# GNN node update: per-source edge sums, three-layer MLP and normalisation

A Trainium2 kernel in raw Bass, and a series of changes to it. Each change is traced through the code, then its result is given.

The kernel sorts the edges by source in two eight-bit digit passes built on one-hot matmuls, sums edge attributes per source in columns of 125 edges, and runs a three-layer network over ND dense items and NE edge items. Every engine executes the same `walk` of steps and interleaves its pipeline work with its share of the sort, the `sums` phase and the `gather` phase. Pool gathers attributes and node rows by indirect DMA through four-slot index buffers that DVE fills; SP stashes the gathered rows in `x_rows` and later loads them back as edge items. Counting semaphores order the engines, and inside a register loop nearly every threshold grows by a multiple of the loop counter. The asserts, with `NPAY * EC` columns in the 512 of `perm_ps`, admit `EC` = 20 or 100; the numbers below are for 100, so `NE` = 25, `AT_KEYS` = 52, `AT_SUMS` = 56 and `AT_GATHER` = 80.

## The inputs

The reference program's inputs, by name, type and shape:

~~~text
x: float32 [50000, 128]
src: int32 [12500]
dst: int32 [12500]
edge_attr_128: float32 [12500, 128]
L0_gnn_W0: float32 [256, 128]
L0_gnn_b0: float32 [128]
L0_gnn_W2: float32 [128, 128]
L0_gnn_b2: float32 [128]
L0_gnn_W3: float32 [128, 128]
L0_gnn_b3: float32 [128]
~~~

## The kernel

This version passes the check below. Parts that the changes do not touch are left out, as marked.

~~~python
from contextlib import ExitStack
import concourse.bass as bass
from concourse import mybir
ALU = mybir.AluOpType
ACT = mybir.ActivationFunctionType
AX_X = mybir.AxisListType.X
F32 = mybir.dt.float32
BF16 = mybir.dt.bfloat16
I32 = mybir.dt.int32
P = 128
J = 4
EP = 125
DIG = 256
UNIT = 5
NPAY = 4
EPS = 1e-5
ROUND = 12582912.0
SKIP = 65536.0
def gnn_resnorm(nc, x, src, attr, W0, b0, W2, b2, W3, b3, key_rows, x_rows, out):
    N, F = x.shape
    E = src.shape[0]
    assert F == P and E % (EP * J) == 0 and N < DIG * DIG and N < SKIP
    EC = E // EP
    ROWS = J * P
    COLS = J * EP
    ND = -(-N // ROWS)
    NE = EC // J
    NI = ND + NE
    SLOTS = 4
    PASS = EC // UNIT
    LAG = 4
    STEPS = PASS + LAG
    HEAD = 4
    AT_PASS = (HEAD, HEAD + STEPS)
    AT_KEYS = HEAD + 2 * STEPS
    AT_SUMS = AT_KEYS + 4
    AT_GATHER = AT_SUMS + NE - 1
    KEY_PARTS = 5
    AHEAD = 2
    LOOP_GATHER = (ND - 1 - AHEAD - AT_GATHER) // 4
    MID = AT_GATHER + 4 * LOOP_GATHER
    GATHER_END = AT_GATHER + NE - 1
    AT_EDGES = -(-(ND + 5) // 4) * 4
    LOOP_EDGES = (NI - AHEAD - AT_EDGES) // 4
    STEPS_END = NI + 5
    HALF = 16
    BLOCK = P // HALF
    BLOCKS = -(-EC // BLOCK)
    assert PASS % 4 == 0 and LAG == 4 and (NE - 1) % 4 == 0 and EC % UNIT == 0 and HALF * HALF == DIG
    assert MID <= GATHER_END <= AT_EDGES and GATHER_END - NE + 1 + AHEAD < ND
    with ExitStack() as ctx:
        def sb(name, shape, dt=F32):
            return ctx.enter_context(nc.sbuf_tensor(name, shape, dt))
        def psum(name):
            return ctx.enter_context(nc.psum_tensor(name, [P, J * P], F32))
        def sem(name):
            return ctx.enter_context(nc.semaphore(name))
# ... lines 58 to 98 left out
        with ExitStack() as sorting:
            def sb_sort(name, shape, dt=F32):
                return sorting.enter_context(nc.sbuf_tensor(name, shape, dt))
# ... lines 102 to 105 left out
            col_hot = sb_sort("col_hot", [P, 4 * UNIT, EC], BF16)
            col_pay = sb_sort("col_pay", [P, 2 * UNIT, NPAY, EC], BF16)
            onehot = sb_sort("onehot", [P, 2 * UNIT, DIG], BF16)
        sumT = sb("sumT", [P, E])
        src_i = sb("src_i", [P, EC], I32)
        digit_i = sb("digit_i", [P, 2, EC], I32)
        pay = sb("pay", [P, NPAY, EC])
        pay_last = sb("pay_last", [P, UNIT])
        count_half_i = sb("count_half_i", [P, DIG], I32)
# ... lines 115 to 140 left out
        keyB = sb("keyB", [P, E])
        attr_sb = sb("attr_sb", [P, SLOTS, J, P])
        same = sb("same", [P, 2 * J, EP])
        lastT = sb("lastT", [P, EC])
        last_w = sb("last_w", [P, P])
        carry = sb("carry", [P, 2, COLS])
        attr_idx = sb("attr_idx", [P, SLOTS, J], I32)
        x_idx = sb("x_idx", [P, SLOTS, J], I32)
        out_idx = sb("out_idx", [P, SLOTS, J], I32)
        xg_sb = sb("xg_sb", [P, SLOTS, J * P])
        x_sb = sb("x_sb", [P, SLOTS, J * P])
        xT = sb("xT", [P, SLOTS, J * P])
        e1 = sb("e1", [P, 2, J * P])
        e2 = sb("e2", [P, 2, J * P])
        m1 = sb("m1", [P, 2, J * P])
        m2 = sb("m2", [P, 2, J * P])
        h1 = sb("h1", [P, 2, J * P])
        h2 = sb("h2", [P, 2, J * P])
        sq = sb("sq", [P, J, P])
# ... lines 160 to 166 left out
        dve_chain = sem("dve_chain")
        pool_waits = sem("pool_waits")
        sp_waits = sem("sp_waits")
        setup_mm = sem("setup_mm")
        b3_ready = sem("b3_ready")
# ... lines 172 to 192 left out
        keys_stored = sem("keys_stored")
        keyB_loaded = sem("keyB_loaded")
        index_ready = sem("index_ready")
        attr_idx_ready = sem("attr_idx_ready")
        attr_loaded = [sem(f"attr_loaded{k}") for k in range(SLOTS)]
        same_ready = sem("same_ready")
        same_free = sem("same_free")
        sum_ready = sem("sum_ready")
        last_ready = sem("last_ready")
        last_mm = sem("last_mm")
        last_w_ready = sem("last_w_ready")
        carry_ready = sem("carry_ready")
        x_loaded = [sem(f"x_loaded{k}") for k in range(SLOTS)]
        x_gathered = [sem(f"x_gathered{k}") for k in range(SLOTS)]
        x_stashed = [sem(f"x_stashed{k}") for k in range(SLOTS)]
        x_idx_ready = sem("x_idx_ready")
        xT_ps_ready = sem("xT_ps_ready")
        xT_ready = sem("xT_ready")
        l1_ready = sem("l1_ready")
        exp1_ready = sem("exp1_ready")
        min1_ready = sem("min1_ready")
        h1_ready = sem("h1_ready")
        l2_ready = sem("l2_ready")
        exp2_ready = sem("exp2_ready")
# ... lines 217 to 226 left out
        DENSE_ON = [len(range(k, ND, SLOTS)) for k in range(SLOTS)]
        def at_least(eng, semaphore, const, reg=0):
            if isinstance(reg, int):
                if const + reg > 0:
                    eng.wait_ge(semaphore, const + reg)
            else:
                assert const >= 0, const
                eng.wait_ge(semaphore, reg + const)
        def carried_at_least(eng, carrier, semaphore, const, reg=0):
            at_least(eng, semaphore, const, reg)
            if not isinstance(reg, int):
                eng.sem_inc(carrier, 1)
        def cut(ap, const, reg, size):
            if isinstance(reg, int):
                return ap[:, const + reg:const + reg + size]
            return ap[:, bass.ds(reg + const, size)]
        def times(reg, k):
            return reg * k
        def in_pass(batch):
            return 0 <= batch < PASS
        def in_sort(s):
            return AT_PASS[0] <= s < AT_KEYS
        def is_edge(c):
            return c >= ND
        def item_in(c):
            return 0 <= c < NI
        def cols(c):
            return COLS if is_edge(c) else ROWS
        def rows(c):
            return slice(0, EP if is_edge(c) else P)
        def none(*_):
            return []
        def walk(eng, step, hist=none, sort_batch=none, finish=none, first=none, keys=none, before_sums=none, sums=none, middle=none,
                 gather=none, after_gather=none, last=none):
            for c in range(HEAD):
                step(c, 0, 0, hist(c))
            for n in range(2):
                finish(n)
                for t in range(LAG):
                    step(AT_PASS[n] + t, 0, 0, sort_batch(n, t, 0))
                with eng.Fori(0, (PASS - LAG) // 4) as m:
                    for u in range(4):
                        t = LAG + u
                        step(AT_PASS[n] + t, m * 4, m, sort_batch(n, t, m * 4))
                for t in range(PASS, STEPS):
                    step(AT_PASS[n] + t, 0, 0, sort_batch(n, t, 0))
            finish(2)
            first()
            for c in range(AT_KEYS, AT_SUMS):
                step(c, 0, 0, keys(c - AT_KEYS))
            before_sums()
            with eng.Fori(0, (NE - 1) // 4 - 1) as m:
                for u in range(4):
                    step(AT_SUMS + u, m * 4, m, sums(u, m * 4))
            for g in range(NE - 5, NE - 1):
                step(AT_SUMS + g, 0, 0, sums(g, 0))
            middle()
            with eng.Fori(0, LOOP_GATHER) as m:
                for u in range(4):
                    step(AT_GATHER + u, m * 4, m, gather(u, m * 4))
            for c in range(MID, AT_EDGES):
                if c == GATHER_END:
                    after_gather()
                if c == ND + 5:
                    last()
                step(c, 0, 0, gather(c - AT_GATHER, 0) if c < GATHER_END else [])
            if GATHER_END == AT_EDGES:
                after_gather()
            if AT_EDGES == ND + 5:
                last()
            with eng.Fori(0, LOOP_EDGES) as m:
                for u in range(4):
                    step(AT_EDGES + u, m * 4, m, [])
            for c in range(AT_EDGES + 4 * LOOP_EDGES, STEPS_END):
                step(c, 0, 0, [])
        def run(parts, beside):
            beside = list(beside)
            for part in parts:
                part()
                if beside:
                    beside.pop(0)()
            for part in beside:
                part()
        block = ctx.enter_context(nc.Block())
        @block.sync
        def _(sp):
            sp.dma_start(src_i[0:EP, :], src.rearrange("(p c) -> p c", p=EP)).then_inc(src_loaded, 16)
            sp.dma_start(w0x[:], W0[0:P, :]).then_inc(weights_loaded, 16)
            sp.dma_start(w0e[:], W0[P:2 * P, :]).then_inc(weights_loaded, 16)
            sp.dma_start(w2[:], W2[:, :]).then_inc(weights_loaded, 16)
            sp.dma_start(w3[:], W3[:, :]).then_inc(weights_loaded, 16)
            for k, b in enumerate((b0, b2, b3)):
                sp.dma_start(b_in[:, k:k + 1], b.rearrange("(p a) -> p a", a=1)).then_inc(weights_loaded, 16)
            def rows_of(ap, c, m):
                if c == ND - 1:
                    part = ap[N - ROWS:N, :]
                elif isinstance(m, int):
                    part = ap[c * ROWS:(c + 1) * ROWS, :]
                else:
                    part = ap[bass.ds(m * (4 * ROWS) + c * ROWS, ROWS), :]
                return part.rearrange("(p j) f -> p (j f)", p=P)
            def x_rows_of(e, r):
                part = x_rows[bass.ds(r * EP + e * EP, EP), :] if not isinstance(r, int) else x_rows[e * EP:(e + 1) * EP, :]
                return part
            def stash(e, r):
                carried_at_least(sp, sp_waits, x_gathered[e % SLOTS], 64 * (e // SLOTS + 1), times(r, 64 // SLOTS))
                sp.dma_start(x_rows_of(e, r), xg_sb[0:EP, e % SLOTS, :]).then_inc(x_stashed[e % SLOTS], 16)
            def load(c, m4, m):
                k = c % SLOTS
                if not item_in(c):
                    return
                carried_at_least(sp, sp_waits, xT_ps_ready, c - SLOTS + 1, m4)
                if not is_edge(c):
                    sp.dma_start(x_sb[:, k, :], rows_of(x, c, m)).then_inc(x_loaded[k], 16)
                else:
                    e = c - ND
                    carried_at_least(sp, sp_waits, x_stashed[e % SLOTS], 16 * (e // SLOTS + 1), times(m, 16))
                    sp.dma_start(x_sb[0:EP, k, :], x_rows_of(e, m4)).then_inc(x_loaded[k], 16)
            def step(c, m4, m, beside):
                load(c + AHEAD, m4, m)
                i = c - 4
                if 0 <= i < ND:
                    carried_at_least(sp, sp_waits, o_ready, i + 1, m4)
                    if i == ND - 1:
                        sp.wait_ge(stored[(i - 1) % SLOTS], 16 * DENSE_ON[(i - 1) % SLOTS])
                    sp.dma_start(rows_of(out, i, m), o_sb[:, i % SLOTS, :]).then_inc(stored[i % SLOTS], 16)
                for part in beside:
                    part()
            for c in range(AHEAD):
                load(c, 0, 0)
            def first():
                sp.wait_ge(keyT_ready, 1)
                sp.dma_start(key_rows.rearrange("(c e) -> c e", e=EP), keyT[0:EC, :]).then_inc(keys_stored, 16)
                sp.wait_ge(keys_stored, 16)
                load_keys(0)
            def load_keys(part):
                size = E // KEY_PARTS
                sp.dma_start(keyB[:, part * size:(part + 1) * size],
                             key_rows[part * size:(part + 1) * size].rearrange("(a e) -> a e", a=1).to_broadcast([P, size]))\
                    .then_inc(keyB_loaded, 16)
            def keys(c):
                return [lambda part=part: load_keys(part) for part in (2 * c + 1, 2 * c + 2) if part < KEY_PARTS]
            walk(sp, step, first=first, keys=keys, gather=lambda e, r: [lambda: stash(e, r)], after_gather=lambda: stash(NE - 1, 0))
            for k in range(SLOTS):
                sp.wait_ge(stored[k], 16 * DENSE_ON[k])
        @block.gpsimd
        def _(pool):
            nc.gpsimd.iota(diff_i[:], pattern=[[1, P]], base=0, channel_multiplier=-1).then_inc(consts_made, 1)
            nc.gpsimd.iota(count_i[:], pattern=[[1, DIG]], base=0, channel_multiplier=0).then_inc(consts_made, 1)
            nc.gpsimd.iota(prow_i[:], pattern=[[0, 1]], base=0, channel_multiplier=1).then_inc(consts_made, 1)
            nc.gpsimd.memset(nibble_hot[:], 0.0).then_inc(tables_cleared, 1)
            pool.wait_ge(biases_ready, 1)
            def sort_batch(n, t, r):
                b = t - 3
                if not in_pass(b):
                    return []
                def one(u):
                    def do():
                        c = UNIT * b + u
                        done = n * EC + c
                        if u == 0:
                            carried_at_least(pool, pool_waits, pay_pool, done, times(r, UNIT))
                            nc.gpsimd.tensor_copy(pay_last[0:EP, :], cut(pay[0:EP, NPAY - 1, :], c, times(r, UNIT), UNIT))\
                                .then_inc(pay_last_ready, 1)
                            carried_at_least(pool, pool_waits, pay_last_ready, n * PASS + b + 1, r)
                        carried_at_least(pool, pool_waits, col_ready, done + 1, times(r, UNIT))
                        carried_at_least(pool, pool_waits, place_free, done + 1, times(r, UNIT))
                        nc.gpsimd.tensor_scalar(col_pay[0:EP, UNIT * (b % 2) + u, NPAY - 1, :],
                                                col_hot[0:EP, UNIT * (b % 4) + u, :],
                                                pay_last[0:EP, u:u + 1], None, ALU.mult).then_inc(pay_pool, 1)
                    return do
                return [one(u) for u in range(UNIT)]
            def gather_attr(g, r):
                gp = g % SLOTS
                carried_at_least(pool, pool_waits, same_free, 2 * J + J * (g - SLOTS + 1), times(r, J))
                carried_at_least(pool, pool_waits, attr_idx_ready, g + 1, r)
                for j in range(J):
                    nc.gpsimd.indirect_dma_start(
                        out=attr_sb[0:EP, gp, j, :], out_offset=None, in_=attr[:, :],
                        in_offset=bass.IndirectOffsetOnAxis(ap=attr_idx[0:EP, gp, j:j + 1], axis=0),
                    ).then_inc(attr_loaded[gp], 16)
            def gather_x(e, r):
                gp = e % SLOTS
                carried_at_least(pool, pool_waits, x_stashed[gp], 16 * (e // SLOTS), times(r, 16 // SLOTS))
                carried_at_least(pool, pool_waits, x_idx_ready, e + 1, r)
                for j in range(J):
                    nc.gpsimd.indirect_dma_start(
                        out=xg_sb[0:EP, e % SLOTS, j * P:(j + 1) * P], out_offset=None, in_=x[:, :],
                        in_offset=bass.IndirectOffsetOnAxis(ap=x_idx[0:EP, e % SLOTS, j:j + 1], axis=0),
                    ).then_inc(x_gathered[gp], 16)
            def scatter_out(c, m4, m):
                k = c % SLOTS
                e = c - ND
                carried_at_least(pool, pool_waits, o_ready, c + 1, m4)
                for j in range(J):
                    nc.gpsimd.indirect_dma_start(
                        out=out[:, :], out_offset=bass.IndirectOffsetOnAxis(ap=out_idx[0:EP, k, j:j + 1], axis=0),
                        in_=o_sb[0:EP, k, j * P:(j + 1) * P], in_offset=None,
                        bounds_check=N - 1, oob_is_err=False,
                    ).then_inc(scattered[k], 16)
            def step(c, m4, m, beside):
                for part in beside:
                    part()
                if item_in(c - 5) and is_edge(c - 5):
                    scatter_out(c - 5, m4, m)
                if item_in(c - 3):
                    i = c - 3
                    q = rows(i)
                    if in_sort(c):
                        carried_at_least(pool, pool_waits, ssq_ready, i + 1, m4)
                        nc.gpsimd.tensor_scalar(var_eps[q, i % 2, :], ssq[q, i % 2, :], EPS, None, ALU.add).then_inc(var_by_pool, 1)
                        at_least(pool, var_by_pool, i + 1 - (HEAD - 3), m4)
                    else:
                        at_least(pool, var_ready, i + 1 - (2 * STEPS if c >= AT_KEYS else 0), m4)
                    carried_at_least(pool, pool_waits, o_ready, i - 1, m4)
                    nc.gpsimd.tensor_tensor(rstd[q, i % 2, :], var_eps[q, i % 2, :], neg_half[q, :], ALU.pow)\
                        .then_inc(rstd_ready, 1)
            def finish(n):
                if n < 2:
                    pool.wait_ge(pay_ready, n + 1)
            def first():
                for g in range(3):
                    gather_attr(g, 0)
            def last():
                for k in range(SLOTS):
                    pool.wait_ge(stored[k], 16 * DENSE_ON[k])
            walk(pool, step, finish=finish, first=first, last=last,
                 sort_batch=sort_batch,
                 sums=lambda g, r: [lambda: gather_attr(g + 3, r) if g + 3 < NE else gather_x(g + 3 - NE, 0)],
                 gather=lambda e, r: [lambda: gather_x(e + 2, r)] if e + 2 < NE else [])
            for k in range(SLOTS):
                pool.wait_ge(scattered[k], 64 * len([i for i in range(ND, NI) if i % SLOTS == k]))
        @block.tensor
        def _(pe):
            T = nc.tensor
            def small_products():
                pe.sem_inc(place_free, 2 * UNIT)
                pe.sem_inc(same_free, 2 * J)
                pe.sem_inc(sum_ready, 2)
# ... lines 466 to 477 left out
            def clear(bank, first):
                return T.matmul(bank[0:EP, :], ones[0:EP, 0:EP], zeros_b[0:EP, :], start=first, stop=not first,
                                skip_group_check=True)
            def hist(c):
                n = c // 2
                bank = rank_ps[n]
                def count_blocks():
                    pe.wait_ge(nibbles_ready, n + 1)
                    for g in range(BLOCKS):
                        mm = T.matmul(bank[:, 0:P], nibble_hot[0:EP, 0, g * P:(g + 1) * P], nibble_hot[0:EP, 1, g * P:(g + 1) * P],
                                      start=(g == 0), stop=(g == BLOCKS - 1))
                    mm.then_inc(blocks_counted, 1)
                def total():
                    pe.wait_ge(digits_folded, n + 1)
                    T.matmul(bank[0:EP, 0:DIG], ones_f[:, 0:EP], digit_sum[:], start=True, stop=True).then_inc(hist_done, 1)
                return [count_blocks if c % 2 == 0 else total]
            def sort_batch(n, t, r):
                reg = times(r, UNIT)
# ... lines 496 to 505 left out
                def place(u):
                    b = t - 4
                    done = n * EC + UNIT * b + u
                    at_least(pe, pay_act, done + 1, reg)
                    at_least(pe, pay_pool, done + 1, reg)
                    T.matmul(perm_ps[0:EP, 0:NPAY * EC], row_hot[0:EP, UNIT * (b % 4) + u, :],
                             col_pay[0:EP, UNIT * (b % 2) + u, :, :].rearrange("p k c -> p (k c)"),
                             start=False, stop=False, skip_group_check=True).then_inc(place_free, 1)
                def piece(u):
                    if in_pass(t - 1):
                        rank(u)
                    if in_pass(t - 4):
                        place(u)
                return [lambda u=u: piece(u) for u in range(UNIT)]
            def finish(n):
                if n > 0:
                    clear(perm_ps, False).then_inc(permuted, 1)
                if n < 2:
                    pe.wait_ge(start_ready, 1)
                    pe.wait_ge(rank_free, n * EC + 1)
                    for bank in rank_ps:
                        for part in range(2):
                            mm = T.matmul(bank[0:EP, 0:DIG], ones[0:1, 0:EP], start_b[0:1, n, part, :],
                                          start=(part == 0), stop=False, skip_group_check=True)
                    mm.then_inc(rank_ready, 1)
                    pe.wait_ge(pay_ready, n + 1)
                    clear(perm_ps, True)
            def first():
                pe.wait_ge(key_ready, 1)
                T.matmul(rank_ps[0][0:EP, 0:EC], next_row[0:EP, 0:EP], key[0:EP, 0:EC], start=True, stop=False)
                T.matmul(rank_ps[0][0:EP, 0:EC], next_col[0:EP, 0:EP], key[0:EP, 1:EC + 1],
                         start=False, stop=True).then_inc(key_mm, 1)
                T.transpose(perm_ps[0:EC, 0:EP], key[0:EP, 0:EC], ident[0:EP, 0:EP]).then_inc(key_mm, 1)
                pe.wait_ge(index_ready, 1)
            def sums(g, r):
                def one(j):
                    def do():
                        if j == 0:
                            at_least(pe, attr_loaded[g % SLOTS], 64 * (g // SLOTS + 1), times(r, 64 // SLOTS))
                            at_least(pe, sum_ready, g + 1, r)
                        at_least(pe, same_ready, J * g + j + 1, times(r, J))
                        T.matmul(rank_ps[g % 2][:, j * EP:(j + 1) * EP], attr_sb[0:EP, g % SLOTS, j, :],
                                 same[0:EP, J * (g % 2) + j, :],
                                 start=(j == 0), stop=(j == J - 1), skip_group_check=True).then_inc(same_free, 1)
                    return do
                return [one(j) for j in range(J)]
            def middle():
                for part in sums(NE - 1, 0):
                    part()
                pe.wait_ge(last_ready, 1)
                T.matmul(perm_ps[0:EC, 0:P], lastT[:], w0e[:], start=True, stop=True).then_inc(last_mm, 1)
            def add_bias(ps, k, n, done):
                T.matmul(ps, bias_rows[0:3, k, :], ones_row[0:3, 0:n], start=False, stop=True).then_inc(done, 1)
# ... lines 559 to 575 left out
            def turn(c, m4, m):
                q = EP if is_edge(c) else P
                at_least(pe, x_loaded[c % SLOTS], 16 * (c // SLOTS + 1), times(m, 16))
                at_least(pe, xT_ready, c, m4)
# ... lines 580 to 601 left out
            def step(c, m4, m, beside):
                parts = []
                if item_in(c - 1):
                    parts.append(lambda: layer1(c - 1, m4, m))
                if item_in(c):
                    parts.append(lambda: turn(c, m4, m))
                if item_in(c - 2):
                    parts.append(lambda: layer2(c - 2, m4))
                if item_in(c - 3):
                    parts.append(lambda: layer3(c - 3, m4))
                run(parts, beside)
# ... lines 613 to 615 left out
        def _(act):
            A = nc.scalar
            def sort_batch(n, t, r):
                b = t - 3
                if not in_pass(b):
                    return []
                def one(u):
                    def do():
                        c = UNIT * b + u
                        at_least(act, col_ready, n * EC + c + 1, times(r, UNIT))
                        at_least(act, place_free, n * EC + c + 1, times(r, UNIT))
                        for k in range(NPAY - 1):
                            paid = A.activation(col_pay[0:EP, UNIT * (b % 2) + u, k, :],
                                                col_hot[0:EP, UNIT * (b % 4) + u, :], ACT.Copy,
                                                scale=cut(pay[0:EP, k, :], c, times(r, UNIT), 1))
                        paid.then_inc(pay_act, 1)
                    return do
                return [one(u) for u in range(UNIT)]
            def finish(n):
                if n < 2:
                    act.wait_ge(pay_ready, n + 1)
            def copy_sums(g, r):
                def do():
                    at_least(act, same_free, 2 * J + J * (g + 1), times(r, J))
                    A.copy(cut(sumT[:, :], COLS * g, times(r, COLS), COLS), rank_ps[g % 2][:, 0:COLS]).then_inc(sum_ready, 1)
                return [list] * (J + 1) + [do]
            def turned(c, m4):
                n = cols(c)
                at_least(act, xT_ps_ready, c + 1, m4)
                at_least(act, z_ready, c - SLOTS + 1, m4)
                A.activation(xT[:, c % SLOTS, 0:n], xT_ps[:, 0:n], ACT.Identity, bias=bias_x[:, 0:1]).then_inc(xT_ready, 1)
            def exp(c, m4, ps, ready, bias, e, free, done):
                n = cols(c)
                at_least(act, ready, c + 1, m4)
                at_least(act, free, c - 1, m4)
                A.activation(e[:, c % 2, 0:n], ps[:, 0:n], ACT.Exp, bias=bias[:, 0:1]).then_inc(done, 1)
# ... lines 652 to 660 left out
            def variance(c, m4):
                q = rows(c)
                at_least(act, ssq_ready, c + 1, m4)
                A.activation(var_eps[q, c % 2, :], ssq[q, c % 2, :], ACT.Identity, bias=eps[q, 0:1]).then_inc(var_ready, 1)
            def step(c, m4, m, beside):
                parts = []
                if item_in(c - 1):
                    parts.append(lambda: exp(c - 1, m4, l1_ps, l1_ready, minus_one if in_sort(c) else bias1, e1,
                                             h1_ready, exp1_ready))
                if item_in(c):
                    parts.append(lambda: turned(c, m4))
                if item_in(c - 2):
                    parts.append(lambda: exp(c - 2, m4, l2_ps, l2_ready, minus_one if in_sort(c) else bias2, e2,
                                             h2_ready, exp2_ready))
                if item_in(c - 3):
                    parts.append(lambda: squares(c - 3, m4))
                    if not in_sort(c):
                        parts.append(lambda: variance(c - 3, m4))
                run(parts, beside)
# ... lines 680 to 683 left out
        def _(dve):
            chain = [0]
            def link(ins):
                chain[0] += 1
                ins.then_inc(dve_chain, 1)
                dve.wait_ge(dve_chain, chain[0])
            V = nc.vector
# ... lines 691 to 720 left out
            def biases():
# ... lines 722 to 733 left out
                link(V.tensor_scalar(bias_rest[:, 1:2], bias2[:], 1.0, None, ALU.add))
                for part in range(3):
                    link(V.tensor_copy(bias_low[:], bias_rest[:]))
                    link(V.tensor_copy(bias_parts[:, :, part], bias_low[:]))
                    if part < 2:
                        link(V.tensor_tensor(bias_rest[:], bias_rest[:], bias_parts[:, :, part], ALU.subtract))
                V.memset(picked[:], 0.0).then_inc(biases_ready, 1)
                dve.wait_ge(setup_mm, 3)
                V.tensor_copy(bias_rows[0:3, 0, :], z_ps[0][0:3, 0:P])
                V.tensor_copy(bias_rows[0:3, 1, :], z_ps[1][0:3, 0:P]).then_inc(biases_ready, 1)
            def digits():
                dve.wait_ge(src_loaded, 16)
                V.tensor_scalar(digit_i[0:EP, 0, :], src_i[0:EP, :], 8, None, ALU.logical_shift_right)
                link(V.tensor_scalar(digit_i[0:EP, 1, :], src_i[0:EP, :], DIG - 1, None, ALU.bitwise_and))
                link(V.tensor_copy(pay[0:EP, 0:2, 0:EC], digit_i[0:EP, :, :]))
            def make_onehot(d, const, reg, slot):
                V.tensor_scalar(onehot[0:EP, slot, :], count[0:EP, :], cut(pay[0:EP, d, :], const, reg, 1), None,
                                ALU.is_equal).then_inc(onehot_ready, 1)
            def hist(c):
# ... lines 753 to 765 left out
                def fold():
                    dve.wait_ge(blocks_counted, n + 1)
                    link(V.tensor_tensor(block_sum[:], rank_ps[n][:, 0:P], same_block[:], ALU.mult))
                    link(V.reduce_sum(half_sum[:], block_sum[:].rearrange("p (k v) -> p v k", v=HALF), AX_X))
                    V.tensor_tensor(digit_sum[:].rearrange("p (a v) -> p a v", v=HALF),
                                    half_sum[:].rearrange("p (a v) -> p a v", a=1).to_broadcast([P, HALF, HALF]),
                                    same_half[:].rearrange("p (a v) -> p a v", v=HALF), ALU.mult).then_inc(digits_folded, 1)
                return [nibbles if c % 2 == 0 else fold]
            def starts():
                for n in range(2):
# ... lines 776 to 785 left out
            def sort_batch(n, t, r):
# ... lines 787 to 790 left out
                def digit(u):
                    if not in_pass(t):
                        return
                    c = UNIT * t + u
                    at_least(dve, rank_ready, ranked + c - 6, reg)
                    make_onehot(1 - n, c, reg, c % (2 * UNIT))
                def extract(u):
                    if not in_pass(t - 1 if u >= 0 else t - 2):
                        return
                    c = UNIT * (t - 1) + u
# ... lines 801 to 804 left out
                def quotient():
                    if not in_pass(t - 2):
                        return
                    at_least(dve, rank_free, n * EC + old + UNIT + 1, reg)
                    V.tensor_scalar(cut(quot[0:EP, :], old, reg, UNIT), cut(pos[0:EP, :], old, reg, UNIT),
                                    1.0 / EP, -(EP // 2) / EP, ALU.mult, ALU.add).then_inc(place_known, 1)
                def column():
                    if not in_pass(t - 2):
                        return
                    at_least(dve, place_known, known + 1, r3)
                    V.tensor_scalar(cut(pos_col[0:EP, :], old, reg, UNIT), cut(quot[0:EP, :], old, reg, UNIT),
                                    ROUND, ROUND, ALU.add, ALU.subtract).then_inc(place_known, 1)
                def row():
                    if not in_pass(t - 2):
                        return
                    at_least(dve, place_known, known + 2, r3)
                    V.scalar_tensor_tensor(out=cut(pos_row[0:EP, :], old, reg, UNIT), in0=cut(pos_col[0:EP, :], old, reg, UNIT),
                                           scalar=-float(EP), in1=cut(pos[0:EP, :], old, reg, UNIT),
                                           op0=ALU.mult, op1=ALU.add).then_inc(place_known, 1)
                def hots(u):
# ... lines 825 to 832 left out
                    V.tensor_scalar(col_hot[0:EP, slot, :], count[0:EP, 0:EC], cut(pos_col[0:EP, :], old + u, reg, 1), None,
                                    ALU.is_equal).then_inc(col_ready, 1)
                return [lambda: (extract(-1), digit(0), quotient(), digit(1), column()),
                        lambda: (extract(0), row(), digit(2), hots(0)),
                        lambda: (extract(1), hots(1)),
                        lambda: (extract(2), digit(3), hots(2)),
                        lambda: (extract(3), digit(4), hots(3), hots(4))]
            def finish(n):
                if n == 0:
                    starts()
                    dve.sem_inc(pay_ready, 1)
                else:
                    dve.wait_ge(permuted, n)
                    V.tensor_copy(pay[0:EP, :, 0:EC], perm_ps[0:EP, 0:NPAY * EC].rearrange("p (k c) -> p k c", k=NPAY))\
                        .then_inc(pay_ready, 1)
                dve.wait_ge(pay_ready, n + 1)
            def attr_indices(g, r):
                gp = g % SLOTS
                at_least(dve, attr_loaded[gp], 64 * (g // SLOTS), times(r, 64 // SLOTS))
                V.tensor_copy(attr_idx[0:EP, gp, :], cut(edge_i[0:EP, :], J * g, times(r, J), J)).then_inc(attr_idx_ready, 1)
            def x_indices(e, r):
                at_least(dve, x_gathered[e % SLOTS], 64 * (e // SLOTS), times(r, 64 // SLOTS))
                V.tensor_copy(x_idx[0:EP, e % SLOTS, :], cut(key_i[0:EP, :], J * e, times(r, J), J)).then_inc(x_idx_ready, 1)
            def next_indices(g, r):
                if 0 <= g < NE - SLOTS:
                    attr_indices(g + SLOTS, r)
                elif g == NE - SLOTS:
                    for e in range(3):
                        x_indices(e, 0)
            def gather(e, r):
                return [list] * 3 + [lambda: x_indices(e + 3, r)] if e + 3 < NE else []
            def first():
                V.scalar_tensor_tensor(out=edge_f[0:EP, :], in0=pay[0:EP, 2, 0:EC], scalar=float(EC),
                                       in1=pay[0:EP, 3, 0:EC], op0=ALU.mult, op1=ALU.add)
                V.scalar_tensor_tensor(out=key[0:EP, 0:EC], in0=pay[0:EP, 0, 0:EC], scalar=float(DIG),
                                       in1=pay[0:EP, 1, 0:EC], op0=ALU.mult, op1=ALU.add).then_inc(key_ready, 1)
                dve.wait_ge(key_ready, 1)
                V.tensor_copy(key_i[0:EP, :], key[0:EP, 0:EC])
                V.tensor_copy(edge_i[0:EP, :], edge_f[0:EP, :])
                dve.wait_ge(key_mm, 2)
                V.tensor_copy(keyT[0:EC, :], perm_ps[0:EC, 0:EP]).then_inc(keyT_ready, 1)
                link(V.tensor_tensor(dup[0:EP, :], key[0:EP, 0:EC], rank_ps[0][0:EP, 0:EC], ALU.is_equal))
                link(V.scalar_tensor_tensor(out=target[0:EP, :], in0=dup[0:EP, :], scalar=SKIP, in1=key[0:EP, 0:EC],
                                            op0=ALU.mult, op1=ALU.add))
                V.tensor_copy(target_i[0:EP, :], target[0:EP, :]).then_inc(index_ready, 1)
                dve.wait_ge(index_ready, 1)
                for g in range(SLOTS):
                    attr_indices(g, 0)
            def before_sums():
                dve.wait_ge(keyB_loaded, 16)
                for part in sums(-1, 0):
                    part()
            def sums(g, r):
                def one(j):
                    def do():
                        c = J * (g + 1) + j
                        if c == J * 2:
                            dve.wait_ge(keyB_loaded, 16 * KEY_PARTS)
                        at_least(dve, same_free, c + 1, times(r, J))
                        V.tensor_scalar(same[0:EP, c % (2 * J), :], cut(keyB[0:EP, :], EP * c, times(r, J * EP), EP),
                                        cut(key[0:EP, :], c, times(r, J), 1), None, ALU.is_equal).then_inc(same_ready, 1)
                    return do
                return [one(j) for j in range(J)] + [lambda: next_indices(g, r)]
            def middle():
                dve.wait_ge(sum_ready, NE + 2)
                last = sumT[:, :].rearrange("p (c e) -> p c e", e=EP)[:, :, EP - 1]
                V.tensor_copy(lastT[:], last).then_inc(last_ready, 1)
                dve.wait_ge(last_ready, 1)
                V.memset(last, 0.0)
                dve.wait_ge(last_mm, 1)
                V.tensor_copy(last_w[0:EC, :], perm_ps[0:EC, 0:P]).then_inc(last_w_ready, 1)
            def elu(s, c, m4, ps, bias, neg_bias, e, exp_ready, mn, min_ready, h, used, done):
                n = cols(c)
                at_least(dve, exp_ready, c + 1, m4)
                if in_sort(s):
                    at_least(dve, used, c - 1, m4)
                    V.scalar_tensor_tensor(out=h[:, c % 2, 0:n], in0=e[:, c % 2, 0:n], scalar=1.0, in1=ps[:, 0:n],
                                           op0=ALU.min, op1=ALU.max).then_inc(done, 1)
                    return
                at_least(dve, done, c - 1, m4)
                V.tensor_scalar(mn[:, c % 2, 0:n], e[:, c % 2, 0:n], 1.0, bias[:, 0:1], ALU.min, ALU.add).then_inc(min_ready, 1)
                at_least(dve, min_ready, c + 1 - (2 * STEPS if s >= AT_KEYS else 0), m4)
                at_least(dve, used, c - 1, m4)
                V.scalar_tensor_tensor(out=h[:, c % 2, 0:n], in0=ps[:, 0:n], scalar=neg_bias[:, 0:1],
                                       in1=mn[:, c % 2, 0:n], op0=ALU.max, op1=ALU.add).then_inc(done, 1)
            def carries(c, m4, m):
                e = c - ND
                at_least(dve, l1_ready, c - 1, m4)
                if c == ND:
                    dve.wait_ge(last_w_ready, 1)
                V.tensor_scalar(carry[0:EC, c % 2, :], cut(keyB[0:EC, :], e * COLS, times(m, 4 * COLS), COLS),
                                keyT[0:EC, EP - 1:EP], None, ALU.is_equal).then_inc(carry_ready, 1)
            def normalise(c, m4, m):
# ... lines 926 to 928 left out
                if is_edge(c):
# ... lines 930 to 932 left out
                    V.tensor_copy(out_idx[0:EP, k, :], cut(target_i[0:EP, :], (c - ND) * J, times(m, 4 * J), J))
                else:
                    at_least(dve, stored[k], 16 * (c // SLOTS), times(m, 16))
                V.tensor_tensor(o_sb[q, k, :].rearrange("p (j f) -> p j f", j=J),
# ... lines 937 to 939 left out
            def step(c, m4, m, beside):
                def first_layer():
                    if item_in(c) and is_edge(c):
                        carries(c, m4, m)
                    if item_in(c - 1):
                        elu(c, c - 1, m4, l1_ps, bias1, neg_bias1, e1, exp1_ready, m1, min1_ready, h1, l2_ready, h1_ready)
                def second_layer():
                    if item_in(c - 4):
                        normalise(c - 4, m4, m)
                    if item_in(c - 2):
                        elu(c, c - 2, m4, l2_ps, bias2, neg_bias2, e2, exp2_ready, m2, min2_ready, h2, z_ready, h2_ready)
                run([list, first_layer, second_layer], beside)
            constants()
            biases()
            digits()
            walk(dve, step, hist=hist, sort_batch=sort_batch, finish=finish, first=first, before_sums=before_sums,
                 sums=sums, middle=middle, gather=gather)
_INS = ['x', 'src', 'edge_attr_128', 'L0_gnn_W0', 'L0_gnn_b0', 'L0_gnn_W2', 'L0_gnn_b2', 'L0_gnn_W3', 'L0_gnn_b3']
def kernel(**inputs):
# ... lines 959 to 964 left out
    for name in _INS:
        a = _np.ascontiguousarray(inputs[name])
        arrays[f"in_{name}_dram"] = a
        args.append(nc.dram_tensor(f"in_{name}_dram", a.shape, _mybir.dt.from_np(a.dtype), kind="ExternalInput").ap())
    key_rows = nc.dram_tensor("key_rows_dram", inputs['src'].shape, _mybir.dt.float32, kind="Internal").ap()
    out = nc.dram_tensor("out_0_dram", inputs['x'].shape, _mybir.dt.float32, kind="ExternalOutput").ap()
    x_rows = nc.dram_tensor('x_rows_dram', (inputs['src'].shape[0] // J, J * inputs['x'].shape[1]), _mybir.dt.float32, kind='Internal').ap()
# ... lines 972 to 975 left out
~~~

## The check

Each version is built for the chip and then run in the instruction-level simulator with its race detector on. The run must end, and the outputs must be finite and agree with the reference within bounds. A version can fail by a data race (a PSUM bank conflict among them), a semaphore race, a deadlock, NaN or inf, wrong values, a read of memory that it has not written, or a refusal by the build. The simulator fills memory that was never written with NaN and refuses most reads of bytes that still belong to an earlier tile.

## Change 1, to the kernel above

~~~diff
--- before.py
+++ after.py
@@ -147,7 +147,7 @@
         attr_idx = sb("attr_idx", [P, SLOTS, J], I32)
         x_idx = sb("x_idx", [P, SLOTS, J], I32)
         out_idx = sb("out_idx", [P, SLOTS, J], I32)
-        xg_sb = sb("xg_sb", [P, SLOTS, J * P])
+        xg_sb = sb("xg_sb", [P, 2, J * P])
         x_sb = sb("x_sb", [P, SLOTS, J * P])
         xT = sb("xT", [P, SLOTS, J * P])
         e1 = sb("e1", [P, 2, J * P])
@@ -329,8 +329,8 @@
                 part = x_rows[bass.ds(r * EP + e * EP, EP), :] if not isinstance(r, int) else x_rows[e * EP:(e + 1) * EP, :]
                 return part
             def stash(e, r):
-                carried_at_least(sp, sp_waits, x_gathered[e % SLOTS], 64 * (e // SLOTS + 1), times(r, 64 // SLOTS))
-                sp.dma_start(x_rows_of(e, r), xg_sb[0:EP, e % SLOTS, :]).then_inc(x_stashed[e % SLOTS], 16)
+                carried_at_least(sp, sp_waits, x_gathered[e % 2], 64 * (e // 2 + 1), times(r, 32))
+                sp.dma_start(x_rows_of(e, r), xg_sb[0:EP, e % 2, :]).then_inc(x_stashed[e % 2], 16)
             def load(c, m4, m):
                 k = c % SLOTS
                 if not item_in(c):
@@ -340,7 +340,7 @@
                     sp.dma_start(x_sb[:, k, :], rows_of(x, c, m)).then_inc(x_loaded[k], 16)
                 else:
                     e = c - ND
-                    carried_at_least(sp, sp_waits, x_stashed[e % SLOTS], 16 * (e // SLOTS + 1), times(m, 16))
+                    carried_at_least(sp, sp_waits, x_stashed[e % 2], 16 * (e // 2 + 1), times(m, 32))
                     sp.dma_start(x_sb[0:EP, k, :], x_rows_of(e, m4)).then_inc(x_loaded[k], 16)
             def step(c, m4, m, beside):
                 load(c + AHEAD, m4, m)
@@ -406,12 +406,12 @@
                         in_offset=bass.IndirectOffsetOnAxis(ap=attr_idx[0:EP, gp, j:j + 1], axis=0),
                     ).then_inc(attr_loaded[gp], 16)
             def gather_x(e, r):
-                gp = e % SLOTS
-                carried_at_least(pool, pool_waits, x_stashed[gp], 16 * (e // SLOTS), times(r, 16 // SLOTS))
+                gp = e % 2
+                carried_at_least(pool, pool_waits, x_stashed[gp], 16 * (e // 2), times(r, 8))
                 carried_at_least(pool, pool_waits, x_idx_ready, e + 1, r)
                 for j in range(J):
                     nc.gpsimd.indirect_dma_start(
-                        out=xg_sb[0:EP, e % SLOTS, j * P:(j + 1) * P], out_offset=None, in_=x[:, :],
+                        out=xg_sb[0:EP, gp, j * P:(j + 1) * P], out_offset=None, in_=x[:, :],
                         in_offset=bass.IndirectOffsetOnAxis(ap=x_idx[0:EP, e % SLOTS, j:j + 1], axis=0),
                     ).then_inc(x_gathered[gp], 16)
             def scatter_out(c, m4, m):
@@ -445,15 +445,16 @@
                 if n < 2:
                     pool.wait_ge(pay_ready, n + 1)
             def first():
-                for g in range(3):
-                    gather_attr(g, 0)
+                gather_attr(0, 0)
+                gather_attr(1, 0)
             def last():
                 for k in range(SLOTS):
                     pool.wait_ge(stored[k], 16 * DENSE_ON[k])
             walk(pool, step, finish=finish, first=first, last=last,
                  sort_batch=sort_batch,
-                 sums=lambda g, r: [lambda: gather_attr(g + 3, r) if g + 3 < NE else gather_x(g + 3 - NE, 0)],
-                 gather=lambda e, r: [lambda: gather_x(e + 2, r)] if e + 2 < NE else [])
+                 sums=lambda g, r: [lambda: gather_attr(g + 2, r)] if g + 2 < NE else [],
+                 middle=lambda: gather_x(0, 0),
+                 gather=lambda e, r: [lambda: gather_x(e + 1, r)])
             for k in range(SLOTS):
                 pool.wait_ge(scattered[k], 64 * len([i for i in range(ND, NI) if i % SLOTS == k]))
         @block.tensor
@@ -851,16 +852,10 @@
                 at_least(dve, attr_loaded[gp], 64 * (g // SLOTS), times(r, 64 // SLOTS))
                 V.tensor_copy(attr_idx[0:EP, gp, :], cut(edge_i[0:EP, :], J * g, times(r, J), J)).then_inc(attr_idx_ready, 1)
             def x_indices(e, r):
-                at_least(dve, x_gathered[e % SLOTS], 64 * (e // SLOTS), times(r, 64 // SLOTS))
+                at_least(dve, x_gathered[e % 2], 64 * (e // 2 - 1), times(r, 32))
                 V.tensor_copy(x_idx[0:EP, e % SLOTS, :], cut(key_i[0:EP, :], J * e, times(r, J), J)).then_inc(x_idx_ready, 1)
-            def next_indices(g, r):
-                if 0 <= g < NE - SLOTS:
-                    attr_indices(g + SLOTS, r)
-                elif g == NE - SLOTS:
-                    for e in range(3):
-                        x_indices(e, 0)
             def gather(e, r):
-                return [list] * 3 + [lambda: x_indices(e + 3, r)] if e + 3 < NE else []
+                return [list] * 3 + [lambda: x_indices(e + 2, r)] if e + 2 < NE else []
             def first():
                 V.scalar_tensor_tensor(out=edge_f[0:EP, :], in0=pay[0:EP, 2, 0:EC], scalar=float(EC),
                                        in1=pay[0:EP, 3, 0:EC], op0=ALU.mult, op1=ALU.add)
@@ -876,24 +871,24 @@
                                             op0=ALU.mult, op1=ALU.add))
                 V.tensor_copy(target_i[0:EP, :], target[0:EP, :]).then_inc(index_ready, 1)
                 dve.wait_ge(index_ready, 1)
-                for g in range(SLOTS):
+                for g in range(3):
                     attr_indices(g, 0)
             def before_sums():
-                dve.wait_ge(keyB_loaded, 16)
+                dve.wait_ge(keyB_loaded, 16 * KEY_PARTS)
                 for part in sums(-1, 0):
                     part()
             def sums(g, r):
                 def one(j):
                     def do():
                         c = J * (g + 1) + j
-                        if c == J * 2:
-                            dve.wait_ge(keyB_loaded, 16 * KEY_PARTS)
                         at_least(dve, same_free, c + 1, times(r, J))
                         V.tensor_scalar(same[0:EP, c % (2 * J), :], cut(keyB[0:EP, :], EP * c, times(r, J * EP), EP),
                                         cut(key[0:EP, :], c, times(r, J), 1), None, ALU.is_equal).then_inc(same_ready, 1)
                     return do
-                return [one(j) for j in range(J)] + [lambda: next_indices(g, r)]
+                return [one(j) for j in range(J)] + ([lambda: attr_indices(g + 3, r)] if 0 <= g < NE - 3 else [])
             def middle():
+                x_indices(0, 0)
+                x_indices(1, 0)
                 dve.wait_ge(sum_ready, NE + 2)
                 last = sumT[:, :].rearrange("p (c e) -> p c e", e=EP)[:, :, EP - 1]
                 V.tensor_copy(lastT[:], last).then_inc(last_ready, 1)
~~~

The change cuts `xg_sb` to two slots, counts `x_gathered` and `x_stashed` by `e % 2`, shortens the Pool and DVE lead of both gathers, and waits for all of `keyB` before the sums. Two things are to be checked: whether `gather_x` refills an `xg_sb` slot only after its `stash` has completed, and whether every index batch is published once, before its gather, without a cyclic wait.

`gather_x` for batch `e` waits for `16 * (e // 2)` on `x_stashed[gp]`. Each stash adds 16, so that is the full total of this parity's stashes up to batch `e - 2`. `stash(e)` cannot contribute, because it first waits for `64 * (e // 2 + 1)` on `x_gathered`, four transfers of 16 per batch. In the loops `r` is `4m`, so `times(r, 8)` and `times(r, 32)` add two batches per trip. A slot is refilled only after its stash.

`first` publishes attribute batches 0 to 2 and `sums(g)` publishes `g + 3` for `g` from 0 to 21: 25 batches, once each. `middle` publishes x batches 0 and 1, `gather` 2 to 24. Count `g + 1` thus means batch `g`. At sums step `g` DVE waits for batch `g - 1`, issued by Pool at step `g - 3` or in `first`. At gather step `e`, `gather_x(e + 1, r)` needs DVE's and SP's step `e - 1`, and DVE needs batch `e - 2`. SP issues all `keyB` parts by step 53, before DVE's wait. No circle closes.

Verdict: it passes the check.

Result: the version passed the check.

## Change 2, on top of change 1

This one passes the check and is taken as given; a later change starts from it.

~~~diff
--- before.py
+++ after.py
@@ -203,8 +203,8 @@
         last_w_ready = sem("last_w_ready")
         carry_ready = sem("carry_ready")
         x_loaded = [sem(f"x_loaded{k}") for k in range(SLOTS)]
-        x_gathered = [sem(f"x_gathered{k}") for k in range(SLOTS)]
-        x_stashed = [sem(f"x_stashed{k}") for k in range(SLOTS)]
+        x_gathered = [sem(f"x_gathered{k}") for k in range(2)]
+        x_stashed = [sem(f"x_stashed{k}") for k in range(2)]
         x_idx_ready = sem("x_idx_ready")
         xT_ps_ready = sem("xT_ps_ready")
         xT_ready = sem("xT_ready")
~~~

## Change 3, to the kernel above

~~~diff
--- before.py
+++ after.py
@@ -203,8 +203,8 @@
         last_w_ready = sem("last_w_ready")
         carry_ready = sem("carry_ready")
         x_loaded = [sem(f"x_loaded{k}") for k in range(SLOTS)]
-        x_gathered = [sem(f"x_gathered{k}") for k in range(SLOTS)]
-        x_stashed = [sem(f"x_stashed{k}") for k in range(SLOTS)]
+        x_gathered = [sem(f"x_gathered{k}") for k in range(2)]
+        x_stashed = [sem(f"x_stashed{k}") for k in range(2)]
         x_idx_ready = sem("x_idx_ready")
         xT_ps_ready = sem("xT_ps_ready")
         xT_ready = sem("xT_ready")
@@ -329,8 +329,8 @@
                 part = x_rows[bass.ds(r * EP + e * EP, EP), :] if not isinstance(r, int) else x_rows[e * EP:(e + 1) * EP, :]
                 return part
             def stash(e, r):
-                carried_at_least(sp, sp_waits, x_gathered[e % SLOTS], 64 * (e // SLOTS + 1), times(r, 64 // SLOTS))
-                sp.dma_start(x_rows_of(e, r), xg_sb[0:EP, e % SLOTS, :]).then_inc(x_stashed[e % SLOTS], 16)
+                carried_at_least(sp, sp_waits, x_gathered[e % 2], 64 * (e // 2 + 1), times(r, 32))
+                sp.dma_start(x_rows_of(e, r), xg_sb[0:EP, e % SLOTS, :]).then_inc(x_stashed[e % 2], 16)
             def load(c, m4, m):
                 k = c % SLOTS
                 if not item_in(c):
@@ -340,7 +340,7 @@
                     sp.dma_start(x_sb[:, k, :], rows_of(x, c, m)).then_inc(x_loaded[k], 16)
                 else:
                     e = c - ND
-                    carried_at_least(sp, sp_waits, x_stashed[e % SLOTS], 16 * (e // SLOTS + 1), times(m, 16))
+                    carried_at_least(sp, sp_waits, x_stashed[e % 2], 16 * (e // 2 + 1), times(m, 32))
                     sp.dma_start(x_sb[0:EP, k, :], x_rows_of(e, m4)).then_inc(x_loaded[k], 16)
             def step(c, m4, m, beside):
                 load(c + AHEAD, m4, m)
@@ -406,8 +406,8 @@
                         in_offset=bass.IndirectOffsetOnAxis(ap=attr_idx[0:EP, gp, j:j + 1], axis=0),
                     ).then_inc(attr_loaded[gp], 16)
             def gather_x(e, r):
-                gp = e % SLOTS
-                carried_at_least(pool, pool_waits, x_stashed[gp], 16 * (e // SLOTS), times(r, 16 // SLOTS))
+                gp = e % 2
+                carried_at_least(pool, pool_waits, x_stashed[gp], 16 * (e // 2 - 1), times(r, 8))
                 carried_at_least(pool, pool_waits, x_idx_ready, e + 1, r)
                 for j in range(J):
                     nc.gpsimd.indirect_dma_start(
@@ -851,7 +851,7 @@
                 at_least(dve, attr_loaded[gp], 64 * (g // SLOTS), times(r, 64 // SLOTS))
                 V.tensor_copy(attr_idx[0:EP, gp, :], cut(edge_i[0:EP, :], J * g, times(r, J), J)).then_inc(attr_idx_ready, 1)
             def x_indices(e, r):
-                at_least(dve, x_gathered[e % SLOTS], 64 * (e // SLOTS), times(r, 64 // SLOTS))
+                at_least(dve, x_gathered[e % 2], 64 * (e // 2 - 1), times(r, 32))
                 V.tensor_copy(x_idx[0:EP, e % SLOTS, :], cut(key_i[0:EP, :], J * e, times(r, J), J)).then_inc(x_idx_ready, 1)
             def next_indices(g, r):
                 if 0 <= g < NE - SLOTS:
~~~

The change keeps four slots in `xg_sb` but counts gathers and stashes on two semaphores each, chosen by `e % 2`, with rescaled thresholds. Two things are to be checked: whether the `x_gathered` count in `stash` can be reached only once all four transfers of batch `e` have landed, and whether the `x_stashed` count in `gather_x` proves that batch `e - 4` has left its slot.

`stash(0)` waits for `64 * (e // 2 + 1)` = 64 on `x_gathered[0]`, and batches 0 and 2 each add four increments of 16 to that semaphore. Pool issues `gather_x(0, 0)` at sums step 22 and batch 2 at the first gather step. For batch 2 the wait on `x_stashed[0]` is `16 * (2 // 2 - 1)` = 0, and `x_idx_ready` at 3 is met by the three `x_indices` calls that DVE makes together. Batch 2 can be in flight beside batch 0, and 48 from batch 0 with 16 from batch 2 make 64. The wait may pass on either batch's transfers, and `stash(0)` can copy an unfinished slot.

`gather_x(4)` waits for 16 on `x_stashed[0]`, and SP issues `stash(2)` without waiting for `stash(0)` to complete. With 125 rows a stash uses five DMA engines; the Trainium skill's page "DMA: Bandwidth & Descriptors" states that the sequencer then writes the other 11 increments immediately. Two stashes give 22 before any data lands. This second fault belongs to a later batch, so the gather count is met first.

Verdict: it fails with a semaphore race.

Result: the version failed with a semaphore race.

~~~text
SemaphoreRace: SP (I-493) waits for semaphore $148 x_gathered0 >= 64, which can be met by Pool (I-1676) (incremented it to 16), Pool (I-1679) (incremented it to 32), Pool (I-1682) (incremented it to 48), Pool (I-1685) (incremented it to 64) and also by Pool (I-1722) (incremented it to 80), Pool (I-1725) (incremented it to 96), Pool (I-1728) (incremented it to 112), Pool (I-1731) (incremented it to 128): on hardware the wait may pass after either.
~~~

## Change 4, on top of change 2

~~~diff
--- before.py
+++ after.py
@@ -871,10 +871,10 @@
                                             op0=ALU.mult, op1=ALU.add))
                 V.tensor_copy(target_i[0:EP, :], target[0:EP, :]).then_inc(index_ready, 1)
                 dve.wait_ge(index_ready, 1)
-                for g in range(3):
+                for g in range(SLOTS):
                     attr_indices(g, 0)
             def before_sums():
-                dve.wait_ge(keyB_loaded, 16 * KEY_PARTS)
+                dve.wait_ge(keyB_loaded, 16)
                 for part in sums(-1, 0):
                     part()
             def sums(g, r):
~~~

The change makes `first` on DVE call `attr_indices` for `SLOTS` batches instead of three, and makes `before_sums` wait for 16 on `keyB_loaded` instead of `16 * KEY_PARTS`. Two things are to be checked: whether `attr_idx_ready` at `g + 1` still means that batch `g` is written in `attr_idx`, and whether every `keyB` column has landed before `sums` or `carries` reads it.

`first` on DVE publishes batches 0 to 3, so `attr_idx_ready` stands at 4. `sums(g, r)` in the version it starts from runs `attr_indices(g + 3, r)` from `g` = 0, so `sums(0)` writes batch 3 into slot 3 again, as increment 5. That write's wait on `attr_loaded[3]` is for 0. At the next step Pool runs `gather_attr(3, r)`: `same_free` at 8 is PE's initial credit, and `attr_idx_ready` at 4 was met in `first`. Pool's previous `o_ready` and `var_ready` waits concern items DVE handled earlier. The gather's read of `attr_idx` slot 3 and the second write are unordered: a data race. The rewritten values are equal, but batch 4 is now increment 6 while `gather_attr(4)` waits for 5, so stale indices can follow.

`before_sums` now waits for 16, one part of `E // KEY_PARTS` columns, or 20 blocks of `EP`, and `sums` holds no other wait on `keyB_loaded`. Block 20 is read in `sums(4)` with no direct wait on `keyB_loaded` for its part. By then `elu` has needed item 58, whose load SP issued in step 56, behind every part on the same queue and with 128 rows over all 16 DMA engines, so that part has landed.

Verdict: it fails with a data race.

Result: the version failed with a data race.

~~~text
RaceCondition: Single-core race (core 0)
READ(attr_idx) without proper synchronization with prior op WRITE(attr_idx) which is DVE instruction #1202, but this READ is only synchronized with DVE instructions through #1191.
Prior Instruction I-9343 : DVE TensorCopy out=[dt.int32@attr_idx_set+12:[[16, 125], [1, 4]]] in=[dt.int32@edge_i_set:R[DVE_tmp_9348][[100, 125], [1, 4]]]  update:S[attr_idx_ready]++1
Current Instruction I-1553 :  PL DMACopy out=[dt.float32@attr_sb_set+1536:[[2048, 125], [1, 128]]] in=[dt.float32@in_edge_attr_128_dram_set:[[128, 12500], [1, 128]], dt.int32@attr_idx_set+12:[[16, 125], [1, 1]], R[Pool_last_index_1551]] queue=qPoolDynamic mode=Copy oob_is_err=True cce_op=AluOpType.bypass single_packet=False ant_dge_precooked=False  update:S[attr_loaded3]+=16
~~~

## Change 5, to the kernel above

~~~diff
--- before.py
+++ after.py
@@ -240,10 +240,16 @@
             if isinstance(reg, int):
                 return ap[:, const + reg:const + reg + size]
             return ap[:, bass.ds(reg + const, size)]
+        def columns(const, reg, size):
+            return slice(const + reg, const + reg + size) if isinstance(reg, int) else bass.ds(reg + const, size)
+        def act_payloads(u):
+            return NPAY - 2 if u in (1, 3) else NPAY - 1
         def times(reg, k):
             return reg * k
         def in_pass(batch):
             return 0 <= batch < PASS
+        def items_in_sort(k):
+            return 2 * STEPS - max(0, k - HEAD)
         def in_sort(s):
             return AT_PASS[0] <= s < AT_KEYS
         def is_edge(c):
@@ -365,7 +371,7 @@
                              key_rows[part * size:(part + 1) * size].rearrange("(a e) -> a e", a=1).to_broadcast([P, size]))\
                     .then_inc(keyB_loaded, 16)
             def keys(c):
-                return [lambda part=part: load_keys(part) for part in (2 * c + 1, 2 * c + 2) if part < KEY_PARTS]
+                return [lambda: load_keys(c + 1)]
             walk(sp, step, first=first, keys=keys, gather=lambda e, r: [lambda: stash(e, r)], after_gather=lambda: stash(NE - 1, 0))
             for k in range(SLOTS):
                 sp.wait_ge(stored[k], 16 * DENSE_ON[k])
~~~

The change adds the helpers `columns`, `act_payloads` and `items_in_sort`, and makes SP's `keys` issue one `load_keys` part per step. Two things are to be checked: whether parts 1 to 4 are each issued once and counted before DVE passes `16 * KEY_PARTS` on `keyB_loaded`, and whether the `keyB` columns read before that wait are covered by the earlier wait for 16.

`walk` calls `keys(c - AT_KEYS)` in steps 52 to 55, so SP issues `load_keys(1)` to `load_keys(4)` once each after `load_keys(0)` in `first`. Five parts of 16 make 80, exactly `16 * KEY_PARTS`, so DVE's wait at `c == J * 2`, in step 57, covers every column. SP's step 55 waits for `o_ready` at 52 and `xT_ps_ready` at 54, work of DVE step 55 and PE step 53, so no circle forms. The helpers only define functions.

Before that wait, `sums(-1)` and `sums(0)` read blocks 0 to 7, columns 0 to 999 of the 2500 in part 0. `before_sums` follows DVE step 55, where `elu` needs item 54 and so `turn`'s wait on its `x_loaded`. SP issued that load in step 52, behind part 0 on the same queue, with 128 rows over all 16 DMA engines. The Trainium skill's page "DMA: Bandwidth & Descriptors" states that an increment lands only after every earlier write from that engine. Part 0 has landed by then.

Verdict: it passes the check.

Result: the version passed the check.

## Change 6, to the kernel above

~~~diff
--- before.py
+++ after.py
@@ -445,15 +445,16 @@
                 if n < 2:
                     pool.wait_ge(pay_ready, n + 1)
             def first():
-                for g in range(3):
-                    gather_attr(g, 0)
+                gather_attr(0, 0)
+                gather_attr(1, 0)
             def last():
                 for k in range(SLOTS):
                     pool.wait_ge(stored[k], 16 * DENSE_ON[k])
             walk(pool, step, finish=finish, first=first, last=last,
                  sort_batch=sort_batch,
-                 sums=lambda g, r: [lambda: gather_attr(g + 3, r) if g + 3 < NE else gather_x(g + 3 - NE, 0)],
-                 gather=lambda e, r: [lambda: gather_x(e + 2, r)] if e + 2 < NE else [])
+                 sums=lambda g, r: [lambda: gather_attr(g + 2, r)] if g + 2 < NE else [],
+                 middle=lambda: gather_x(0, 0),
+                 gather=lambda e, r: [lambda: gather_x(e + 1, r)])
             for k in range(SLOTS):
                 pool.wait_ge(scattered[k], 64 * len([i for i in range(ND, NI) if i % SLOTS == k]))
         @block.tensor
~~~

The change makes Pool issue `gather_attr` two batches ahead instead of three and `gather_x` one ahead instead of two, with `gather_x(0, 0)` moved to `middle`. Two things are to be checked: whether every attribute and x batch is still gathered exactly once, and whether DVE's unchanged waits on `attr_loaded` and `x_gathered` can always be met by gathers that Pool issues without waiting on DVE in turn.

`first` gathers attribute batches 0 and 1, and `sums` gathers `g + 2` for `g` from 0 to 22, which gives 2 to 24; at `g` = 23 the list is empty. `middle` gathers x batch 0. `walk` calls `gather` for `e` from 0 to `NE - 2` = 23, so `gather_x(e + 1, r)` gives 1 to 24. All 25 batches of each kind are issued once. In the loop the constant `2 * J + J * (g - SLOTS + 1)` starts at 4 for batch 2, so the assert in `at_least` holds.

At sums step `g` DVE runs `attr_indices(g + SLOTS, r)`, which needs batch `g` loaded. Pool issued it at step `g - 2` or in `first`, after DVE's index write of step `g - 4` or `first` and PE's batch `g - 4`. At gather step `e`, `x_indices(e + 3, r)` needs x batch `e - 1`, issued at Pool's step `e - 2` or in `middle`. That gather needs indices from DVE's step `e - 4` or sums step 21, and `stash` of batch `e - 5`. Every wait reaches back to an earlier step.

Verdict: it passes the check.

Result: the version passed the check.
